# A change to a kernel

A Trainium2 kernel in raw Bass. Each change is traced through the code before it is run; then its result is given, and at the end why.

## The inputs

The reference program's inputs, by name, type and shape:

~~~text
x: float32 [1, 512, 512]
ctx_1024: float32 [1, 8192, 512]
L0_xattn_Wq: float32 [512, 512]
L0_xattn_bq: float32 [512]
L0_xattn_Wk: float32 [512, 512]
L0_xattn_bk: float32 [512]
L0_xattn_Wv: float32 [512, 512]
L0_xattn_bv: float32 [512]
L0_xattn_Wo: float32 [512, 512]
L0_xattn_bo: float32 [512]
L0_attn_mask: int32 [4, 1024]
L0_attn_Wq: float32 [512, 512]
L0_attn_bq: float32 [512]
L0_attn_Wk: float32 [512, 512]
L0_attn_bk: float32 [512]
L0_attn_Wv: float32 [512, 512]
L0_attn_bv: float32 [512]
L0_attn_Wo: float32 [512, 512]
L0_attn_bo: float32 [512]
L0_ffn_router_w: float32 [8, 512]
L0_ffn_router_b: float32 [8]
L0_ffn_expert_weights: float32 [8, 512, 512]
~~~

## The kernel

This version passes the check below. Parts that the changes do not touch are left out, as marked.

~~~python
import math
from contextlib import ExitStack
import numpy as np
import concourse.bass as bass
from concourse import mybir
F32 = mybir.dt.float32
F32R = mybir.dt.float32r
U32 = mybir.dt.uint32
ACT = mybir.ActivationFunctionType
ALU = mybir.AluOpType
AX = mybir.AxisListType
P = 128
S = 512
D = 512
C = D // P
KEYS = 8192
H = 16
HD = D // H
KB = 512
BLOCKS = KEYS // KB
KT = KEYS // P
EPS = 1e-5
QUADS = KT // 4
SLOTS = 32
AHEAD = 8
PV_LAG = 2
UNITS = C * (KEYS // 512)
PARTS = UNITS + 1
BANKS = 3
LOADS = 4
OWNER = "BABABABPBABBABAP"
POOL_QUADS = [q for q in range(QUADS) if OWNER[q] in "AB"]
VEC_QUADS = [q for q in range(QUADS) if OWNER[q] == "A"]
PE_QUADS = [q for q in range(QUADS) if OWNER[q] == "P"]
# ... lines 35 to 52 left out
def project_context(nc, ins, scratch, ident, ones, stacks, maxima, room):
# ... lines 54 to 56 left out
    with ExitStack() as ctx:
        def sb(name, shape, dt=F32):
            return ctx.enter_context(nc.sbuf_tensor(name, shape, dt))
        def sem(name):
            return ctx.enter_context(nc.semaphore(name))
        whi = sb("whi", [P, 2, C, D], F32R)
        wlo = sb("wlo", [P, 2, C, D], F32R)
# ... lines 64 to 74 left out
        bank = [ctx.enter_context(nc.psum_tensor(f"proj{j}", [P, 512], F32)) for j in range(8)]
# ... lines 76 to 158 left out
        def _(pool):
            pool.memset(ident[:, :], 0.0).then_inc(ident_done, 1)
            pool.memset(ones[:, :], 1.0)
            pool.wait_ge(ident_done, 1)
            pool.affine_select(out=ident[:, :], in_=ident[:, :], compare_op=ALU.not_equal, fill=1.0,
                               base=0, pattern=[[-1, P]], channel_multiplier=1).then_inc(ident_done, 1)
            for h in range(2):
                pool.wait_ge(ident_done, 2 + h)
                pool.memset(keys[3 * HD:3 * HD + 1, h, :].bitcast(F32), 1.0).then_inc(ident_done, 1)
# ... lines 168 to 186 left out
            def values_out(b, done, first):
                if not first:
                    act.wait_ge(v_stored, 16 * b)
                for t in range(2):
                    act.wait_ge(proj_done, done + t + 1)
                    act.activation(vout[:, :, t, :], bank[4 + t][:, :].rearrange("p (h d) -> p h d", d=HD),
                                   ACT.Copy).then_inc(va_done, 1)
# ... lines 194 to 248 left out
            def values_out(b, done, first):
                if not first:
                    dve.wait_ge(v_stored, 16 * b)
                for t in range(2, C):
                    dve.wait_ge(proj_done, done + t + 1)
                    dve.tensor_copy(vout[:, :, t, :], bank[2 + t][:, :].rearrange("p (h d) -> p h d", d=HD)).then_inc(vv_done, 1)
# ... lines 255 to 290 left out
            def unit(i, u, t, first):
                b = 2 * i + u
                n = C * b + t
                if t == 0:
                    pe.wait_ge(k_stacked[u], 96 * (i + 1))
                    if first:
                        pe.wait_ge(q_stacked, 16 * 12)
                if not (first and u == 0 and t < 2):
                    pe.wait_ge(part_done, n - 1)
                pe.matmul(bank[6 + t % 2][:, :], q1[0:3 * HD, 0, t * P:(t + 1) * P],
                          keys[0:3 * HD, 0, bass.ds(b * KB, KB)], start=True, stop=True).then_inc(p1_ready, 1)
# ... lines 302 to 306 left out
            def values(b, u, first, tiles=range(C)):
                for t in tiles:
                    if t >= 2:
                        pe.wait_ge(va_done, 2 * b + t - 1)
                    elif not first:
                        pe.wait_ge(vv_done, 2 * (b - 1) + t + 1)
                    for c in range(C):
                        for x, w, n in ((chi, whi, 0), (chi, wlo, 1), (clo, whi, 2)):
                            m = pe.matmul(bank[4 + t % 2][:, :], x[:, u, c, t * P:(t + 1) * P], w[:, 1, c, :],
                                          start=c == 0 and n == 0, stop=c == C - 1 and n == 2)
                    m.then_inc(proj_done, 1)
# ... lines 318 to 370 left out
def pool_adds(q):
    return sum(1 + (OWNER[k] == "B") for k in POOL_QUADS if k <= q) - 1
def vec_adds(q):
    return sum(2 for k in VEC_QUADS if k <= q) - 1
def attend(nc, scratch, ident, ones, stacks, maxima, o_part, den_d):
# ... lines 376 to 378 left out
    with ExitStack() as ctx:
        def sb(name, shape, dt=F32):
            return ctx.enter_context(nc.sbuf_tensor(name, shape, dt))
        def ps(name, shape):
            return ctx.enter_context(nc.psum_tensor(name, shape, F32))
        def sem(name):
            return ctx.enter_context(nc.semaphore(name))
        KS, KM = 3 * HD, 3 * HD + 1
# ... lines 387 to 402 left out
        def _(sp):
            def rows(h):
                return bass.ds(h * HD, HD)
            def load_q(q, q_in, h, u):
                for k, src in enumerate((qhi_d, qhi_d, qlo_d)):
                    sp.dma_start(q[k * HD:(k + 1) * HD, u, :].bitcast(F32), src[rows(h), :]).then_inc(q_in[u], 16)
            def load_keys(h, u, c):
                n = KEYS // LOADS
                for k, src in enumerate((khi_d, klo_d, khi_d)):
                    sp.dma_start(keys[k * HD:(k + 1) * HD, u, c * n:(c + 1) * n].bitcast(F32),
                                 src[rows(h), c * n:(c + 1) * n]).then_inc(keys_in[u][c], 16)
            def load_v(h, u):
                sp.dma_start(vh[:, u].rearrange("p k d -> p (k d)"),
                             v_d[bass.ds(h, 1)].rearrange("h p b n -> p (h b n)")).then_inc(v_in[u], 16)
            def store_den(h, u):
                sp.wait_ge(den_evac, h + 1)
                sp.dma_start(den_d[:, bass.ds(h, 1), :].rearrange("j h n -> j (h n)"),
                             den_sb[0:P:HD, u, :]).then_inc(den_stored, 16)
            for u in range(2):
                load_v(u, u)
            with sp.Fori(0, H // 2 - 1) as i:
                for u in range(2):
                    h = 2 * i + u
                    sp.wait_ge(p1_ready, UNITS * (h + 1))
                    load_q(q1, q1_in, h + 2, u)
                    for c in range(LOADS):
                        sp.wait_ge(score_ready, KT * h + (c + 1) * KT // LOADS)
                        load_keys(h + 2, u, c)
                    load_q(q2, q2_in, h + 2, u)
                    sp.wait_ge(pv_done, QUADS * (h + 1))
                    load_v(h + 2, u)
                    store_den(h, u)
            for h in (H - 2, H - 1):
                store_den(h, h % 2)
            sp.wait_ge(den_stored, 16 * H)
# ... lines 438 to 446 left out
        def _(pe):
            def unit(i, u, h, base, n):
                c, t = n // C, n % C
                per = UNITS // LOADS
                if n % per == 0 and not first_pair(i):
                    pe.wait_ge(keys_in[u][n // per], 48 * i)
                if n == 0:
                    pe.wait_ge(q1_in[u], 48 * i)
                freed = n - free_at(u, n)
                pe.wait_ge(part_done, base + freed - (freed <= 0))
                if n == 2:
                    pe.wait_ge(turn_copied, h)
                pe.matmul(pass1[bank_of(u, n)][:, :], q1[0:KS, u, t * P:(t + 1) * P],
                          keys[0:KS, u, c * 512:(c + 1) * 512], start=True, stop=True).then_inc(p1_ready, 1)
            def turn(u, h):
                pe.wait_ge(part_done, PARTS * (h + 1))
                for t in range(C):
                    m = pe.matmul(pass1[bank_of(1 - u, 2)][0:1, t * P:(t + 1) * P], mx[:, t:t + 1], ident[:, :], start=True, stop=True)
                m.then_inc(turned, 1)
            def scores(i, u, h, base, k, first):
# ... lines 467 to 472 left out
                pe.matmul(score[bank_of(u, k)][:, :], keys[0:KM, u, k * P:(k + 1) * P], q2[0:KM, u, :],
                          start=True, stop=True).then_inc(score_ready, 1)
            def values(i, u, h, q, first):
                if q == 0:
                    pe.wait_ge(v_in[u], 16 * (i + 1))
                    if not first:
                        pe.wait_ge(o_evac, h)
                if q == PE_QUADS[0] and not first:
                    pe.wait_ge(den_evac, h)
                if q in PE_QUADS:
                    for j in range(4):
                        pe.matmul(den_ps[j * HD:(j + 1) * HD, :], ones[:, 0:HD], prob[:, (4 * q + j) % SLOTS, :],
                                  start=q == PE_QUADS[0], stop=j == 3 and q == PE_QUADS[-1])
                for j in range(4):
                    m = pe.matmul(out_ps[j * HD:(j + 1) * HD, :], vh[:, u, 4 * q + j, :], prob[:, (4 * q + j) % SLOTS, :],
                                  start=q == 0, stop=q == QUADS - 1)
                m.then_inc(pv_done, 1)
                if q == QUADS - 1:
                    pe.wait_ge(pool_added, pool_adds(QUADS) * (h + 1))
                    pe.wait_ge(vec_added, vec_adds(QUADS) * (h + 1))
                    for j, part in enumerate((pool_sum[:, u, 0:S], pool_sum[:, u, S:2 * S], vec_sum[:, u, :])):
                        m = pe.matmul(den_ps[j * HD:(j + 1) * HD, :], ones[:, 0:HD], part, start=False, stop=True)
                    m.then_inc(den_done, 1)
            def pair(i, first, last):
                for u in range(2):
                    h = 2 * i + u
                    exps, parts_done = KT * h, [PARTS * (h + d) for d in (1, 2)]
                    for q in range(QUADS):
                        for j, (d, n) in enumerate(units_beside(q)):
                            scores(i, u, h, exps, 4 * q + j, first)
                            if not last or u + d < 2:
                                unit(i + (u + d) // 2, (u + d) % 2, h + d, parts_done[d - 1], n)
                            if n == 1 and not (last and u == 1):
                                turn((u + d - 1) % 2, h + d - 1)
                            if j != 1 or q % 2 == 0:
                                continue
                            for k in (q - 1 - PV_LAG, q - PV_LAG):
                                if k >= 0:
                                    values(i, u, h, k, first and u == 0)
                                elif u == 1:
                                    values(i, 0, h - 1, k + QUADS, first)
                                elif not first:
                                    values(i - 1, 1, h - 1, k + QUADS, False)
            pair(0, True, False)
            with pe.Fori(1, H // 2 - 1) as i:
                pair(i, False, False)
# ... lines 519 to 523 left out
        def _(dve):
            def unit(u, h, base, n):
                dve.wait_ge(p1_ready, base + n + 1)
                if n == 0:
                    dve.wait_ge(part_done, PARTS * h)
                dve.tensor_reduce(parts[:, n % C, n // C:n // C + 1], pass1[bank_of(u, n)][:, :], AX.X, ALU.max).then_inc(part_done, 1)
                if n == UNITS - 1:
                    dve.wait_ge(part_done, PARTS * h + UNITS)
                    dve.wait_ge(turned, h)
                    dve.tensor_reduce(mx[:, :], parts[:, :, :], AX.X, ALU.max).then_inc(part_done, 1)
            def add(u, h, q, j, first):
                total, done = vec_adds(QUADS), vec_adds(q) - 2 + j - 2
                tiles = [prob[:, (4 * q + k) % SLOTS, :] for k in range(4)]
                if q == VEC_QUADS[0]:
                    if j == 2:
                        dve.wait_ge(exp_done, KT * h + 4 * q + 4)
                        if not first:
                            dve.wait_ge(den_done, h - 1)
                        dve.tensor_tensor(vec_sum[:, u, :], tiles[2], tiles[3], ALU.add).then_inc(vec_added, 1)
                    return
                dve.wait_ge(exp_done, KT * h + 4 * q + j + 1)
                dve.wait_ge(vec_added, total * h + done)
                dve.tensor_tensor(vec_sum[:, u, :], tiles[j], vec_sum[:, u, :], ALU.add).then_inc(vec_added, 1)
            def pair(i, first, last):
                for u in range(2):
                    h = 2 * i + u
                    ready = [UNITS * (h + d) for d in (1, 2)]
                    for q in range(QUADS):
                        for j, (d, n) in enumerate(units_beside(q)):
                            if not last or u + d < 2:
                                unit((u + d) % 2, h + d, ready[d - 1], n)
                            if j % 2 and q - 1 in VEC_QUADS:
                                add(u, h, q - 1, 2 + j // 2, first)
            pair(0, True, False)
            with dve.Fori(1, H // 2 - 1) as i:
                pair(i, False, False)
            pair(H // 2 - 1, False, True)
        @block.gpsimd
        def _(pool):
            def add(u, h, q, first):
                total, done = pool_adds(QUADS), pool_adds(q) - 1 - (OWNER[q] == "B")
                two = prob[:, (4 * q) % SLOTS:(4 * q) % SLOTS + 4, :].rearrange("p (a b) n -> p a (b n)", a=2)
                if q == POOL_QUADS[0]:
                    pool.wait_ge(exp_done, KT * h + 4 * q + 4)
                    if not first:
                        pool.wait_ge(den_done, h - 1)
                    pool.tensor_tensor(pool_sum[:, u, :], two[:, 0], two[:, 1], ALU.add).then_inc(pool_added, 1)
                else:
                    for a in range(1 + (OWNER[q] == "B")):
                        pool.wait_ge(exp_done, KT * h + 4 * q + 2 * a + 2)
                        pool.wait_ge(pool_added, total * h + done + a)
                        pool.tensor_tensor(pool_sum[:, u, :], two[:, a], pool_sum[:, u, :], ALU.add).then_inc(pool_added, 1)
            for u in range(2):
                for q in POOL_QUADS:
                    add(u, u, q, True)
            with pool.Fori(1, H // 2) as i:
                for u in range(2):
                    for q in POOL_QUADS:
                        add(u, 2 * i + u, q, False)
        @block.scalar
        def _(act):
            def exponentials(u, h, q, js, first):
                for j in js:
                    k = 4 * q + j
                    if j == 0:
                        ago = SLOTS // 4
                        back, at = (0, q - ago) if q >= ago else (1, q - ago + QUADS)
                        if not (first and u == 0 and back):
                            act.wait_ge(pv_done, QUADS * (h - back) + at + 1)
                            if at in POOL_QUADS:
                                act.wait_ge(pool_added, pool_adds(QUADS) * (h - back) + pool_adds(at))
                            if at in VEC_QUADS:
                                act.wait_ge(vec_added, vec_adds(QUADS) * (h - back) + vec_adds(at))
                    act.wait_ge(score_ready, KT * h + k + 1)
                    act.activation(prob[:, k % SLOTS, :], score[bank_of(u, k)][:, :], ACT.Exp, scale=1.0 / math.sqrt(HD)).then_inc(exp_done, 1)
            def copy_turn(u, h):
                act.wait_ge(turned, h + 1)
                act.activation(q2[KS:KM, u, :], pass1[bank_of(1 - u, 2)][0:1, 0:S], ACT.Copy, scale=-1.0).then_inc(turn_copied, 1)
            def evacuate(u, h, first):
                act.wait_ge(pv_done, QUADS * (h + 1))
                act.activation(o_part[:, bass.ds(h, 1), :].rearrange("p h n -> p (h n)"), out_ps[:, :], ACT.Copy).then_inc(o_evac, 1)
                act.wait_ge(den_done, h + 1)
                if not (first and h == 0):
                    act.wait_ge(den_stored, 16 * h)
                act.activation(den_sb[:, u, :], den_ps[:, :], ACT.Copy).then_inc(den_evac, 1)
            def pair(i, first, last):
                for u in range(2):
                    h = 2 * i + u
                    for q in range(QUADS):
                        exponentials(u, h, q, (0, 1), first)
                        d, n = units_beside(q)[1]
                        if n == 1 and not (last and u == 1):
                            copy_turn((u + d - 1) % 2, h + d - 1)
                        exponentials(u, h, q, (2, 3), first)
                        if q == PV_LAG - 1 and not (first and u == 0):
                            evacuate((u + 1) % 2, h - 1, first)
            pair(0, True, False)
            with act.Fori(1, H // 2 - 1) as i:
                pair(i, False, False)
            pair(H // 2 - 1, False, True)
            evacuate(1, H - 1, False)
def finish(nc, ins, out, ident, ones, o_part, den_d):
    E = ins["experts"].shape[0]
    LINEAR_Q, LINEAR_K, LINEAR_V, LINEAR_O, EXPERTS = 1, 2, 3, 4, 5
    WEIGHTS = EXPERTS + E
    RING = 3
    with ExitStack() as ctx:
        def sb(name, shape, dt=F32):
            return ctx.enter_context(nc.sbuf_tensor(name, shape, dt))
        def sem(name):
            return ctx.enter_context(nc.semaphore(name))
        raw = sb("w_raw", [P, RING, C, D])
        whi = sb("w_high", [P, 2, C, D], F32R)
        wlo = sb("w_low", [P, 2, C, D], F32R)
        x4 = sb("res", [P, C, D])
        xn = sb("xn3", [P, C, D])
        xhi = sb("xnT_high", [P, C, S], F32R)
        xlo = sb("xnT_low", [P, C, S], F32R)
# ... lines 642 to 644 left out
        qT, kT, v, kk = (o_part[:, j * C:(j + 1) * C, :] for j in range(4))
# ... lines 646 to 660 left out
        BR = HD + 1
        brow = sb("bias_split", [BR, 3, D], F32R)
        brow_ones = sb("bias_ones", [BR, P], F32R)
# ... lines 664 to 667 left out
        lgT = sb("logitsT", [E, S])
# ... lines 669 to 677 left out
        coef = sb("coef", [P, C, E])
        coef2 = sb("coef2", [P, C, E])
        bank = [ctx.enter_context(nc.psum_tensor(f"fin{j}", [P, 512], F32)) for j in range(8)]
        consts, den_in, x_in, biases_in = sem("consts"), sem("den_in"), sem("x3_in"), sem("biases_in")
        raw_in = [sem(f"raw_in{j}") for j in range(RING)]
        w_hi, w_lo = sem("w_hi"), sem("w_lo")
# ... lines 684 to 688 left out
        wo_ps, added = sem("wo_ps"), sem("added")
        var_ready, std_ready, xn_ready, xT_ps, xhi_ready, xlo_ready = (sem(n) for n in ("var3", "std3", "xn3_ready", "xT_ps", "xhi_ready", "xlo_ready"))
        qk_ps, neg_ready, elu_parts, qk_ready, v_ps, v_ready, kk_ps, kk_ready = (sem(n) for n in (
            "qk_ps", "neg_ready", "elu_parts", "qk_ready", "v_ps", "v3_ready", "kk_ps", "kk_ready"))
        a_ps, a_ready, lin_ps, lin_out, rec_ready, state_ps, state_ready = (sem(n) for n in (
            "a_ps", "a_ready", "lin_ps", "lin_out", "rec_ready", "state_ps", "state_ready"))
        rt_ps, lgT_ready, logit_ps, negmax, exps, y_ps, y_added, stored = (sem(n) for n in (
            "rt_ps", "lgT_ready", "logit_ps", "negmax", "exps", "y_ps", "y_added", "stored"))
        CONSTS = 1 + 4 + 1 + 4 + 1 + 1 + 3 + 2 + 1 + 2
        block = ctx.enter_context(nc.Block())
        def chunks(a):
            return a.rearrange("(c p) n -> p c n", p=P)
        def tokens(t):
            return slice(t * P, (t + 1) * P)
        @block.sync
        def _(sp):
            weights = [ins[n] for n in ("xWo", "aWq", "aWk", "aWv", "aWo")] + [ins["experts"][e] for e in range(E)]
            def load(w):
                if w >= RING:
                    sp.wait_ge(w_lo, w - RING + 1)
                sp.dma_start(raw[:, w % RING], chunks(weights[w])).then_inc(raw_in[w % RING], 16)
            sp.dma_start(den64[:, :], den_d.rearrange("j h n -> (j h) n")).then_inc(den_in, 16)
            load(0)
            sp.dma_start(cols[:, :, :], ins["bias_cols"]).then_inc(biases_in, 16)
            sp.dma_start(rows[:, :, :], ins["bias_rows"]).then_inc(biases_in, 16)
            sp.dma_start(rbias[:, :], ins["router_b"]).then_inc(biases_in, 16)
            sp.dma_start(rw[:, :, :], chunks(ins["router_wT"])).then_inc(biases_in, 16)
            sp.dma_start(x4[:, :, :], chunks(ins["x"])).then_inc(x_in, 16)
            for w in range(1, WEIGHTS):
                load(w)
            for t in range(C):
                sp.wait_ge(y_added, C * (E - 1) + t + 1)
                sp.dma_start(out[tokens(t), :], x4[:, t, :]).then_inc(stored, 16)
            sp.wait_ge(stored, 16 * C)
        @block.gpsimd
        def _(pool):
            link = Chain(pool, consts)
            link(pool.memset(sel32[:, :], 0.0))
            for j in range(4):
                link(pool.affine_select(out=sel32[:, :], in_=sel32[:, :], compare_op=ALU.not_equal, fill=1.0,
                                        base=-HD * j, pattern=[[-1, HD]], channel_multiplier=1))
            link(pool.memset(sel16[:, :], 0.0))
            for j in range(4):
                link(pool.affine_select(out=sel16[:, :], in_=sel16[:, :], compare_op=ALU.not_equal, fill=1.0,
                                        base=-H * j, pattern=[[-1, H]], channel_multiplier=1))
            link(pool.memset(spread[:, :, :], 0.0))
            sp_v = spread[:, :, :].rearrange("h c (l d) -> h c l d", d=HD)
            link(pool.affine_select(out=sp_v, in_=sp_v, compare_op=ALU.not_equal, fill=1.0,
                                    base=0, pattern=[[-4, C], [-1, 4], [0, HD]], channel_multiplier=1))
            link(pool.memset(brow[:, :, :].bitcast(F32), 0.0))
            link(pool.memset(brow_ones[:, :].bitcast(F32), 1.0))
            link(pool.memset(diag[:, :, :], 1.0))
            d_v = diag[:, :, :].rearrange("p a (j d) -> p a j d", d=HD)
            link(pool.affine_select(out=d_v, in_=d_v, compare_op=ALU.is_ge, fill=0.0,
                                    base=0, pattern=[[0, 4], [-HD, 4], [0, HD]], channel_multiplier=1))
            link(pool.affine_select(out=d_v, in_=d_v, compare_op=ALU.is_ge, fill=0.0,
                                    base=HD - 1, pattern=[[0, 4], [HD, 4], [0, HD]], channel_multiplier=-1))
            link(pool.memset(mask[:, :, :], 1.0))
            link(pool.affine_select(out=mask[:, :, :], in_=mask[:, :, :], compare_op=ALU.is_ge, fill=0.0,
                                    base=0, pattern=[[0, 4], [1, P]], channel_multiplier=-1))
            link(pool.iota(iota[:, :], pattern=[[1, E]], base=0, channel_multiplier=0,
                           allow_small_or_imprecise_dtypes=True))
            def split_low(w):
                pool.wait_ge(w_hi, w + 1)
                pool.tensor_tensor(wlo[:, w % 2], raw[:, w % RING], whi[:, w % 2].bitcast(F32), ALU.subtract).then_inc(w_lo, 1)
            for w in range(EXPERTS + 1):
                split_low(w)
            vlink = Chain(pool, pool_vec)
            for c in range(C):
                pool.wait_ge(lin_out, c + 1)
                pool.wait_ge(rec_ready, c + 1)
                a = att[:, :, tokens(c)]
                vlink(pool.tensor_tensor(a, up[:, c % 2, :].rearrange("p (g n) -> p g n", g=C),
                                         rec[:, c % 2, :].rearrange("p (g n) -> p g n", g=C), ALU.mult))
                pool.wait_ge(ahi_ready, C + c + 1)
                pool.tensor_tensor(alo[:, :, tokens(c)], a, ahi[:, :, tokens(c)].bitcast(F32), ALU.subtract).then_inc(alo_ready, 1)
            for w in range(EXPERTS + 1, WEIGHTS):
                split_low(w)
        @block.tensor
        def _(pe):
            TERMS = ((0, 0), (0, 1), (1, 0))
            def out_projection(t, b, w, row):
                for c in range(C):
                    for n, (i, j) in enumerate(TERMS):
                        pe.matmul(bank[b][:, :], (ahi, alo)[i][:, c, tokens(t)], (whi, wlo)[j][:, w % 2, c, :],
                                  start=c == 0 and n == 0, stop=False)
                pe.matmul(bank[b][:, :], brow_ones[:, :], brow[:, row, :], start=False, stop=True).then_inc(wo_ps, 1)
            def transpose(t, b, n):
                pe.wait_ge(xn_ready, C * n + t + 1)
                for c in range(C):
                    m = pe.transpose(bank[b][:, tokens(c)], xn[:, t, tokens(c)], ident[:, :])
                m.then_inc(xT_ps, 1)
# ... lines 781 to 786 left out
            pe.wait_ge(den_in, 16)
            pe.matmul(bank[0][0:H, :], sel16[:, :], den64[:, :], start=True, stop=True).then_inc(den16_ps, 1)
            pe.wait_ge(rden_ready, 1)
            for g in range(C):
                pe.matmul(bank[g][:, :], spread[:, g, :], rden[:, :], start=True, stop=True).then_inc(spread_ps, 1)
            pe.wait_ge(rows_lo, 1)
            pe.wait_ge(alo_first, C)
            pe.wait_ge(w_lo, 1)
            out_projection(0, 4, 0, 0)
            out_projection(1, 5, 0, 0)
            transpose(0, 0, 0)
            out_projection(2, 6, 0, 0)
            transpose(1, 1, 0)
            out_projection(3, 7, 0, 0)
            transpose(2, 2, 0)
            transpose(3, 3, 0)
            pe.wait_ge(xlo_ready, C)
            for k in range(2):
                w = LINEAR_Q + k
                pe.wait_ge(w_lo, w + 1)
                for g in range(C):
                    for c in range(C):
                        for n, (i, j) in enumerate(TERMS):
                            m = pe.matmul(bank[4 * k + g][:, :], (whi, wlo)[j][:, w % 2, c, tokens(g)], (xhi, xlo)[i][:, c, :],
                                          start=c == 0 and n == 0, stop=c == C - 1 and n == 2)
                    m.then_inc(qk_ps, 1)
            pe.wait_ge(w_lo, LINEAR_V + 1)
            for t in range(C):
                pe.wait_ge(elu_parts, t + 1)
                for c in range(C):
                    for n, (i, j) in enumerate(TERMS):
                        pe.matmul(bank[t][:, :], (xhi, xlo)[i][:, c, tokens(t)], (whi, wlo)[j][:, LINEAR_V % 2, c, :],
                                  start=c == 0 and n == 0, stop=False)
                pe.matmul(bank[t][:, :], brow_ones[:, :], brow[:, 1, :], start=False, stop=True).then_inc(v_ps, 1)
            pe.wait_ge(qk_ready, 2 * C)
            for t in range(C):
                for g in range(C):
                    m = pe.transpose(bank[4 + t][:, tokens(g)], kT[:, g, tokens(t)], ident[:, :])
                m.then_inc(kk_ps, 1)
            def causal_scores(c):
                for l in range(4):
                    r = slice(l * HD, (l + 1) * HD)
                    if c == 0:
                        pe.wait_ge(v_ready, l + 1)
                    else:
                        pe.wait_ge(a_ready, 4 * (c - 1) + l + 1)
                    for g in range(C):
                        m = pe.matmul(bank[l][:, tokens(g)], kT[r, g, tokens(c)], qT[r, g, tokens(c)], start=True, stop=True)
                    m.then_inc(a_ps, 1)
            def sums(c):
                if c == 0:
                    pe.wait_ge(kk_ready, C)
                else:
                    pe.wait_ge(lin_out, c)
                    pe.wait_ge(state_ready, 2 * c)
                pe.wait_ge(a_ready, 4 * (c + 1))
                for g in range(C):
                    for b, w in ((4, v), (5, None)):
                        for l in range(4):
                            lhs = ones[:, 0:HD] if w is None else w[:, c, (4 * g + l) * HD:(4 * g + l + 1) * HD]
                            m = pe.matmul(bank[b][l * HD:(l + 1) * HD, tokens(g)], lhs, masked[:, c % 2, l, tokens(g)],
                                          start=True, stop=c == 0)
                    if c:
                        for j in range(2):
                            m = pe.matmul(bank[4 + j][:, tokens(g)], state[:, j, g, :], qT[:, g, tokens(c)], start=False, stop=True)
                m.then_inc(lin_ps, 1)
                if c < C - 1:
                    for j in range(2):
                        for g in range(C):
                            m = pe.matmul(bank[6 + j][:, tokens(g)], kk[:, c, tokens(g)], (v[:, c, tokens(g)], ones[:, :])[j],
                                          start=c == 0 and g == 0, stop=True, skip_group_check=True)
                        m.then_inc(state_ps, 1)
            def linear_projection(t, b):
                pe.wait_ge(alo_ready, t + 1)
                pe.wait_ge(w_lo, LINEAR_O + 1)
                out_projection(t, b, LINEAR_O, 2)
            causal_scores(0)
            sums(0)
            causal_scores(1)
            sums(1)
            pe.wait_ge(a_ready, 4 * 2)
            linear_projection(0, 3)
            pe.wait_ge(added, C + 1)
            causal_scores(2)
            sums(2)
            linear_projection(1, 3)
            pe.wait_ge(added, C + 2)
            causal_scores(3)
            sums(3)
            pe.wait_ge(a_ready, 4 * C)
            transpose(0, 0, 1)
            linear_projection(2, 3)
            transpose(1, 1, 1)
            pe.wait_ge(state_ready, 2 * (C - 1))
            linear_projection(3, 6)
            transpose(2, 2, 1)
            transpose(3, 7, 1)
            pe.wait_ge(router_lo, 1)
            pe.wait_ge(xlo_ready, 2 * C)
            for c in range(C):
                for n, (i, j) in enumerate(TERMS):
                    m = pe.matmul(bank[7][0:E, :], (rwhi, rwlo)[j][:, c, :], (xhi, xlo)[i][:, c, :],
                                  start=c == 0 and n == 0, stop=c == C - 1 and n == 2)
            m.then_inc(rt_ps, 1)
            n = 0
            for e in range(E):
                w = EXPERTS + e
                pe.wait_ge(w_lo, w + 1)
                for t in range(C):
                    if n >= 7:
                        pe.wait_ge(y_added, n - 6)
                    elif n == 3:
                        pe.wait_ge(added, 2 * C)
                    for c in range(C):
                        for k, (i, j) in enumerate(TERMS):
                            m = pe.matmul(bank[n % 7][:, :], (xhi, xlo)[i][:, c, tokens(t)], (whi, wlo)[j][:, w % 2, c, :],
                                          start=c == 0 and k == 0, stop=c == C - 1 and k == 2)
                    m.then_inc(y_ps, 1)
                    n += 1
                    if n == 1:
                        pe.wait_ge(lgT_ready, 1)
                        for k in range(C):
                            m = pe.transpose(bank[7][:, k * E:(k + 1) * E], lgT[:, tokens(k)], ident[0:E, 0:E])
                        m.then_inc(logit_ps, 1)
        @block.scalar
        def _(act):
            def split_high(w, free=None, count=0):
                act.wait_ge(raw_in[w % RING], 16 * (w // RING + 1))
                if free is not None:
                    act.wait_ge(free, count)
                act.activation(whi[:, w % 2], raw[:, w % RING], ACT.Copy).then_inc(w_hi, 1)
            def root(t, n):
                act.wait_ge(var_ready, C * n + t + 1)
                act.activation(rstd[:, C + t:C + t + 1], rstd[:, t:t + 1], ACT.Sqrt).then_inc(std_ready, 1)
            def transposed(t, b, n):
                act.wait_ge(xT_ps, C * n + t + 1)
                act.activation(xhi[:, :, tokens(t)], bank[b][:, :].rearrange("p (c n) -> p c n", c=C), ACT.Copy).then_inc(xhi_ready, 1)
            split_high(0)
            act.wait_ge(biases_in, 64)
            act.wait_ge(consts, CONSTS)
            act.activation(brow[0:1, :, :], rows[:, :, :], ACT.Copy).then_inc(rows_hi, 1)
            act.activation(rwhi[:, :, :], rw[:, :, :], ACT.Copy).then_inc(router_hi, 1)
            for g in range(C):
                act.wait_ge(spread_ps, g + 1)
                if g >= 2:
                    act.wait_ge(att_mul, g - 1)
                act.activation(tmp[:, g % 2, :], bank[g][:, :], ACT.Copy).then_inc(spread_sb, 1)
            for g in range(C):
                act.wait_ge(att_mul, g + 1)
# ... lines 936 to 939 left out
            transposed(0, 0, 0)
            root(2, 0)
            transposed(1, 1, 0)
            root(3, 0)
            transposed(2, 2, 0)
            transposed(3, 3, 0)
            for n in range(2 * C):
                k, g = n // C, n % C
                if g == 0:
                    split_high(LINEAR_K + k, (wo_ps, qk_ps)[k], C)
                act.wait_ge(neg_ready, n + 1)
                act.activation(tmp[:, n % 2, :], tmp[:, n % 2, :], ACT.Exp).then_inc(act_done, 1)
                act.activation((qT, kT)[k][:, g, :], bank[n][:, :], ACT.Relu, bias=cols[:, 1 + k, g:g + 1]).then_inc(elu_parts, 1)
            split_high(LINEAR_O, qk_ps, 2 * C)
            for t in range(C):
                act.wait_ge(v_ps, t + 1)
                act.activation(v[:, t, :], bank[t][:, :], ACT.Copy).then_inc(v_ready, 1)
            for t in range(C):
                act.wait_ge(kk_ps, t + 1)
                act.activation(kk[:, t, :], bank[4 + t][:, :], ACT.Copy).then_inc(kk_ready, 1)
            split_high(EXPERTS, v_ps, C)
            def sums_out(c):
                act.wait_ge(lin_ps, c + 1)
                if c >= 2:
                    act.wait_ge(ahi_ready, C + c - 1)
                act.activation(down[:, c % 2, :], bank[5][:, :], ACT.Copy, bias=1e-6).then_inc(act_done, 1)
                act.activation(up[:, c % 2, :], bank[4][:, :], ACT.Copy).then_inc(lin_out, 1)
            def high(c):
                act.wait_ge(pool_vec, c + 1)
                act.activation(ahi[:, :, tokens(c)], att[:, :, tokens(c)], ACT.Copy).then_inc(ahi_ready, 1)
            sums_out(0)
            high(0)
# ... lines 972 to 986 left out
            act.wait_ge(rt_ps, 1)
            act.activation(lgT[:, :], bank[7][0:E, :], ACT.Identity, bias=rbias[:, 0:1]).then_inc(lgT_ready, 1)
            act.wait_ge(negmax, 1)
            for t in range(C):
# ... lines 991 to 995 left out
        def _(dve):
            link = Chain(dve, vec)
            def add(t, b, n):
                dve.wait_ge(wo_ps, C * n + t + 1)
                dve.tensor_tensor(x4[:, t, :], bank[b][:, :], x4[:, t, :], ALU.add).then_inc(added, 1)
            def norm(t, n):
                dve.wait_ge(added, C * n + t + 1)
                link(dve.bn_stats(stats[:, t, :], x4[:, t, :]))
                link(dve.bn_aggr(mv[:, t, :], stats[:, t, :]))
                dve.tensor_scalar(rstd[:, t:t + 1], mv[:, t, 1:2], EPS, None, ALU.add).then_inc(var_ready, 1)
                dve.wait_ge(std_ready, C * n + t + 1)
                link(dve.reciprocal(rstd[:, 2 * C + t:2 * C + t + 1], rstd[:, C + t:C + t + 1]))
                if n:
                    dve.wait_ge(xT_ps, C)
                dve.tensor_scalar(xn[:, t, :], x4[:, t, :], mv[:, t, 0:1], rstd[:, 2 * C + t:2 * C + t + 1],
                                  ALU.subtract, ALU.mult).then_inc(xn_ready, 1)
            def transposed_low(t, b, n):
                dve.wait_ge(xhi_ready, C * n + t + 1)
                dve.tensor_tensor(xlo[:, :, tokens(t)], bank[b][:, :].rearrange("p (c n) -> p c n", c=C),
                                  xhi[:, :, tokens(t)].bitcast(F32), ALU.subtract).then_inc(xlo_ready, 1)
            dve.wait_ge(den16_ps, 1)
            dve.reciprocal(rden[:, :], bank[0][0:H, :]).then_inc(rden_ready, 1)
# ... lines 1018 to 1042 left out
            for n in range(2 * C):
                k, g = n // C, n % C
                dve.wait_ge(qk_ps, n + 1)
                if n >= 2:
                    dve.wait_ge(qk_ready, n - 1)
                dve.tensor_scalar(tmp[:, n % 2, :], bank[n][:, :], cols[:, 1 + k, g:g + 1], 0.0, ALU.add, ALU.min).then_inc(neg_ready, 1)
                dve.wait_ge(act_done, n + 1)
                dve.wait_ge(elu_parts, n + 1)
                dst = (qT, kT)[k][:, g, :]
                dve.tensor_tensor(dst, dst, tmp[:, n % 2, :], ALU.add).then_inc(qk_ready, 1)
            def apply_mask(c, l):
                dve.wait_ge(a_ps, 4 * c + l + 1)
                if c >= 2:
                    dve.wait_ge(lin_ps, c - 1)
                dve.tensor_tensor(masked[:, c % 2, l, :], bank[l][:, :], mask[:, :, :].rearrange("p a n -> p (a n)"),
                                  ALU.mult).then_inc(a_ready, 1)
            def invert(c, g):
                dve.wait_ge(act_done, 2 * C + c + 1)
                if c >= 2:
                    dve.wait_ge(pool_vec, c - 1)
                m = dve.reciprocal(rec[:, c % 2, tokens(g)], down[:, c % 2, tokens(g)])
                if g == C - 1:
                    m.then_inc(rec_ready, 1)
            def keep_state(c):
                for j in range(2):
                    dve.wait_ge(state_ps, 2 * c + j + 1)
                    dve.tensor_tensor(state[:, j], bank[6 + j][:, :].rearrange("p (g n) -> p g n", g=C), diag[:, :, :],
                                      ALU.mult).then_inc(state_ready, 1)
# ... lines 1071 to 1074 left out
                apply_mask(1, l)
                invert(0, l)
            keep_state(1)
            add(0, 3, 1)
            for l in range(4):
                apply_mask(2, l)
                invert(1, l)
            keep_state(2)
            norm(0, 1)
            add(1, 3, 1)
            for l in range(4):
                apply_mask(3, l)
                invert(2, l)
            norm(1, 1)
            for l in range(4):
# ... lines 1090 to 1097 left out
            transposed_low(3, 7, 1)
            dve.wait_ge(logit_ps, 1)
            logits = bank[7][:, 0:C * E].rearrange("p (t e) -> p t e", e=E)
            dve.tensor_reduce(small[:, 0, :], logits, AX.X, ALU.max, negate=True).then_inc(negmax, 1)
            dve.wait_ge(exps, C)
            link(dve.reciprocal(small[:, 2, :], small[:, 1, :]))
# ... lines 1104 to 1128 left out
            for e in range(E):
                for t in range(C):
                    dve.wait_ge(y_ps, n + 1)
                    if e:
                        dve.wait_ge(y_added, n - C + 1)
                    dve.scalar_tensor_tensor(x4[:, t, :], bank[n % 7][:, :], coef[:, t, e:e + 1], x4[:, t, :],
                                             ALU.mult, ALU.add).then_inc(y_added, 1)
                    n += 1
def perceiver(nc, ins, out):
    khi_d = nc.dram_tensor("keys_high", (D, KEYS), F32, kind="Internal").ap()
    klo_d = nc.dram_tensor("keys_low", (D, KEYS), F32, kind="Internal").ap()
    qhi_d = nc.dram_tensor("queries_high", (D, S), F32, kind="Internal").ap()
    qlo_d = nc.dram_tensor("queries_low", (D, S), F32, kind="Internal").ap()
    v_d = nc.dram_tensor("values", (H, P, BLOCKS, C * HD), F32, kind="Internal").ap()
    den_d = nc.dram_tensor("denominators", (4, H, S), F32, kind="Internal").ap()
    scratch = (khi_d, klo_d, qhi_d, qlo_d, v_d)
    with ExitStack() as ctx:
        ident = ctx.enter_context(nc.sbuf_tensor("ident", [P, P], F32))
        ones = ctx.enter_context(nc.sbuf_tensor("ones", [P, P], F32))
        o_part = ctx.enter_context(nc.sbuf_tensor("o_part", [P, H, S], F32))
        with ExitStack() as shared:
            keys = shared.enter_context(nc.sbuf_tensor("keys", [P, 2, KEYS], F32R))
            q1 = shared.enter_context(nc.sbuf_tensor("q1", [P, 2, S], F32R))
            q2 = shared.enter_context(nc.sbuf_tensor("q2", [P, 2, S], F32R))
            parts = shared.enter_context(nc.sbuf_tensor("parts", [P, C, UNITS // C], F32))
            mx = shared.enter_context(nc.sbuf_tensor("mx", [P, C], F32))
            maxima = (parts, mx) + tuple(shared.enter_context(nc.semaphore(n)) for n in ("p1_ready", "part_done", "turned", "turn_copied"))
# ... lines 1156 to 1158 left out
def kernel(**inputs):
# ... lines 1160 to 1176 left out
    ins = {k[3:]: nc.dram_tensor(k, v.shape, mybir.dt.from_np(v.dtype), kind="ExternalInput").ap() for k, v in arrays.items()}
    out = nc.dram_tensor("out", (S, D), F32, kind="ExternalOutput").ap()
# ... lines 1179 to 1182 left out
~~~

## The check

Each version is built for the chip and then run in the instruction-level simulator with its race detector on. The run must end, and the outputs must be finite and agree with the reference within bounds. A version can fail by a data race, a semaphore race, a deadlock, NaN or inf, wrong values, a read of memory that it has not written, or a refusal by the build. The simulator fills memory that was never written with NaN and refuses most reads of bytes that still belong to an earlier tile.

## Change 1, to the kernel above

~~~diff
--- before.py
+++ after.py
@@ -504,15 +504,14 @@
                                 unit(i + (u + d) // 2, (u + d) % 2, h + d, parts_done[d - 1], n)
                             if n == 1 and not (last and u == 1):
                                 turn((u + d - 1) % 2, h + d - 1)
-                            if j != 1 or q % 2 == 0:
+                            if j != 1:
                                 continue
-                            for k in (q - 1 - PV_LAG, q - PV_LAG):
-                                if k >= 0:
-                                    values(i, u, h, k, first and u == 0)
-                                elif u == 1:
-                                    values(i, 0, h - 1, k + QUADS, first)
-                                elif not first:
-                                    values(i - 1, 1, h - 1, k + QUADS, False)
+                            if q >= PV_LAG:
+                                values(i, u, h, q - PV_LAG, first and u == 0)
+                            elif u == 1:
+                                values(i, 0, h - 1, q + QUADS - PV_LAG, first)
+                            elif not first:
+                                values(i - 1, 1, h - 1, q + QUADS - PV_LAG, False)
             pair(0, True, False)
             with pe.Fori(1, H // 2 - 1) as i:
                 pair(i, False, False)
@@ -624,7 +623,7 @@
             evacuate(1, H - 1, False)
 def finish(nc, ins, out, ident, ones, o_part, den_d):
     E = ins["experts"].shape[0]
-    LINEAR_Q, LINEAR_K, LINEAR_V, LINEAR_O, EXPERTS = 1, 2, 3, 4, 5
+    LINEAR_V, LINEAR_Q, LINEAR_K, LINEAR_O, EXPERTS = 1, 2, 3, 4, 5
     WEIGHTS = EXPERTS + E
     RING = 3
     with ExitStack() as ctx:
@@ -694,6 +693,7 @@
             "a_ps", "a_ready", "lin_ps", "lin_out", "rec_ready", "state_ps", "state_ready"))
         rt_ps, lgT_ready, logit_ps, negmax, exps, y_ps, y_added, stored = (sem(n) for n in (
             "rt_ps", "lgT_ready", "logit_ps", "negmax", "exps", "y_ps", "y_added", "stored"))
+        Y_BANKS = (4, 5, 0, 1, 2, 3, 6)
         CONSTS = 1 + 4 + 1 + 4 + 1 + 1 + 3 + 2 + 1 + 2
         block = ctx.enter_context(nc.Block())
         def chunks(a):
@@ -702,7 +702,7 @@
             return slice(t * P, (t + 1) * P)
         @block.sync
         def _(sp):
-            weights = [ins[n] for n in ("xWo", "aWq", "aWk", "aWv", "aWo")] + [ins["experts"][e] for e in range(E)]
+            weights = [ins[n] for n in ("xWo", "aWv", "aWq", "aWk", "aWo")] + [ins["experts"][e] for e in range(E)]
             def load(w):
                 if w >= RING:
                     sp.wait_ge(w_lo, w - RING + 1)
@@ -792,51 +792,56 @@
             pe.wait_ge(rows_lo, 1)
             pe.wait_ge(alo_first, C)
             pe.wait_ge(w_lo, 1)
+            def linear_values(t):
+                pe.wait_ge(w_lo, LINEAR_V + 1)
+                pe.wait_ge(xlo_ready, t + 1)
+                pe.wait_ge(added, t + 1)
+                for c in range(C):
+                    for n, (i, j) in enumerate(TERMS):
+                        pe.matmul(bank[4 + t][:, :], (xhi, xlo)[i][:, c, tokens(t)], (whi, wlo)[j][:, LINEAR_V % 2, c, :],
+                                  start=c == 0 and n == 0, stop=False)
+                pe.matmul(bank[4 + t][:, :], brow_ones[:, :], brow[:, 1, :], start=False, stop=True).then_inc(v_ps, 1)
             out_projection(0, 4, 0, 0)
             out_projection(1, 5, 0, 0)
             transpose(0, 0, 0)
             out_projection(2, 6, 0, 0)
             transpose(1, 1, 0)
+            linear_values(0)
             out_projection(3, 7, 0, 0)
             transpose(2, 2, 0)
+            linear_values(1)
             transpose(3, 3, 0)
+            linear_values(2)
+            linear_values(3)
             pe.wait_ge(xlo_ready, C)
             for k in range(2):
                 w = LINEAR_Q + k
                 pe.wait_ge(w_lo, w + 1)
                 for g in range(C):
+                    if k:
+                        pe.wait_ge(v_ready, g + 1)
                     for c in range(C):
                         for n, (i, j) in enumerate(TERMS):
                             m = pe.matmul(bank[4 * k + g][:, :], (whi, wlo)[j][:, w % 2, c, tokens(g)], (xhi, xlo)[i][:, c, :],
                                           start=c == 0 and n == 0, stop=c == C - 1 and n == 2)
                     m.then_inc(qk_ps, 1)
-            pe.wait_ge(w_lo, LINEAR_V + 1)
-            for t in range(C):
-                pe.wait_ge(elu_parts, t + 1)
-                for c in range(C):
-                    for n, (i, j) in enumerate(TERMS):
-                        pe.matmul(bank[t][:, :], (xhi, xlo)[i][:, c, tokens(t)], (whi, wlo)[j][:, LINEAR_V % 2, c, :],
-                                  start=c == 0 and n == 0, stop=False)
-                pe.matmul(bank[t][:, :], brow_ones[:, :], brow[:, 1, :], start=False, stop=True).then_inc(v_ps, 1)
-            pe.wait_ge(qk_ready, 2 * C)
-            for t in range(C):
-                for g in range(C):
-                    m = pe.transpose(bank[4 + t][:, tokens(g)], kT[:, g, tokens(t)], ident[:, :])
-                m.then_inc(kk_ps, 1)
-            def causal_scores(c):
-                for l in range(4):
+            for g in range(C):
+                pe.wait_ge(qk_ready, C + g + 1)
+                for t in range(C):
+                    m = pe.transpose(bank[t][:, tokens(g)], kT[:, g, tokens(t)], ident[:, :])
+            m.then_inc(kk_ps, 1)
+            def causal_scores(c, heads=range(4)):
+                for l in heads:
                     r = slice(l * HD, (l + 1) * HD)
                     if c == 0:
-                        pe.wait_ge(v_ready, l + 1)
+                        pe.wait_ge(kk_ready, l + 1)
                     else:
                         pe.wait_ge(a_ready, 4 * (c - 1) + l + 1)
                     for g in range(C):
                         m = pe.matmul(bank[l][:, tokens(g)], kT[r, g, tokens(c)], qT[r, g, tokens(c)], start=True, stop=True)
                     m.then_inc(a_ps, 1)
             def sums(c):
-                if c == 0:
-                    pe.wait_ge(kk_ready, C)
-                else:
+                if c:
                     pe.wait_ge(lin_out, c)
                     pe.wait_ge(state_ready, 2 * c)
                 pe.wait_ge(a_ready, 4 * (c + 1))
@@ -864,22 +869,39 @@
             sums(0)
             causal_scores(1)
             sums(1)
-            pe.wait_ge(a_ready, 4 * 2)
-            linear_projection(0, 3)
-            pe.wait_ge(added, C + 1)
-            causal_scores(2)
-            sums(2)
-            linear_projection(1, 3)
-            pe.wait_ge(added, C + 2)
-            causal_scores(3)
-            sums(3)
+            for c in range(2, C):
+                causal_scores(c, (0, 1, 2))
+                pe.wait_ge(a_ready, 4 * c)
+                linear_projection(c - 2, 3)
+                pe.wait_ge(added, C + c - 1)
+                causal_scores(c, (3,))
+                sums(c)
+            def expert_tile(n):
+                e, t = n // C, n % C
+                w = EXPERTS + e
+                pe.wait_ge(w_lo, w + 1)
+                pe.wait_ge(xlo_ready, C + (t if e == 0 else C - 1) + 1)
+                if n == 0:
+                    pe.wait_ge(lin_out, C)
+                elif n == 5:
+                    pe.wait_ge(added, 2 * C)
+                elif n >= 7:
+                    pe.wait_ge(y_added, n - 6)
+                for c in range(C):
+                    for k, (i, j) in enumerate(TERMS):
+                        m = pe.matmul(bank[Y_BANKS[n % 7]][:, :], (xhi, xlo)[i][:, c, tokens(t)], (whi, wlo)[j][:, w % 2, c, :],
+                                      start=c == 0 and k == 0, stop=c == C - 1 and k == 2)
+                m.then_inc(y_ps, 1)
             pe.wait_ge(a_ready, 4 * C)
             transpose(0, 0, 1)
             linear_projection(2, 3)
             transpose(1, 1, 1)
+            expert_tile(0)
             pe.wait_ge(state_ready, 2 * (C - 1))
             linear_projection(3, 6)
             transpose(2, 2, 1)
+            expert_tile(1)
+            expert_tile(2)
             transpose(3, 7, 1)
             pe.wait_ge(router_lo, 1)
             pe.wait_ge(xlo_ready, 2 * C)
@@ -888,26 +910,13 @@
                     m = pe.matmul(bank[7][0:E, :], (rwhi, rwlo)[j][:, c, :], (xhi, xlo)[i][:, c, :],
                                   start=c == 0 and n == 0, stop=c == C - 1 and n == 2)
             m.then_inc(rt_ps, 1)
-            n = 0
-            for e in range(E):
-                w = EXPERTS + e
-                pe.wait_ge(w_lo, w + 1)
-                for t in range(C):
-                    if n >= 7:
-                        pe.wait_ge(y_added, n - 6)
-                    elif n == 3:
-                        pe.wait_ge(added, 2 * C)
-                    for c in range(C):
-                        for k, (i, j) in enumerate(TERMS):
-                            m = pe.matmul(bank[n % 7][:, :], (xhi, xlo)[i][:, c, tokens(t)], (whi, wlo)[j][:, w % 2, c, :],
-                                          start=c == 0 and k == 0, stop=c == C - 1 and k == 2)
-                    m.then_inc(y_ps, 1)
-                    n += 1
-                    if n == 1:
-                        pe.wait_ge(lgT_ready, 1)
-                        for k in range(C):
-                            m = pe.transpose(bank[7][:, k * E:(k + 1) * E], lgT[:, tokens(k)], ident[0:E, 0:E])
-                        m.then_inc(logit_ps, 1)
+            for n in range(3, E * C):
+                expert_tile(n)
+                if n == 3:
+                    pe.wait_ge(lgT_ready, 1)
+                    for k in range(C):
+                        m = pe.transpose(bank[7][:, k * E:(k + 1) * E], lgT[:, tokens(k)], ident[0:E, 0:E])
+                    m.then_inc(logit_ps, 1)
         @block.scalar
         def _(act):
             def split_high(w, free=None, count=0):
@@ -940,24 +949,28 @@
             transposed(0, 0, 0)
             root(2, 0)
             transposed(1, 1, 0)
+            def values_out(t):
+                act.wait_ge(v_ps, t + 1)
+                act.activation(v[:, t, :], bank[4 + t][:, :], ACT.Copy).then_inc(v_ready, 1)
+            values_out(0)
             root(3, 0)
             transposed(2, 2, 0)
+            values_out(1)
             transposed(3, 3, 0)
+            split_high(LINEAR_Q, wo_ps, C)
+            values_out(2)
+            values_out(3)
             for n in range(2 * C):
                 k, g = n // C, n % C
                 if g == 0:
-                    split_high(LINEAR_K + k, (wo_ps, qk_ps)[k], C)
+                    split_high(LINEAR_K + k, (v_ps, qk_ps)[k], C)
                 act.wait_ge(neg_ready, n + 1)
                 act.activation(tmp[:, n % 2, :], tmp[:, n % 2, :], ACT.Exp).then_inc(act_done, 1)
                 act.activation((qT, kT)[k][:, g, :], bank[n][:, :], ACT.Relu, bias=cols[:, 1 + k, g:g + 1]).then_inc(elu_parts, 1)
-            split_high(LINEAR_O, qk_ps, 2 * C)
+            act.wait_ge(kk_ps, 1)
             for t in range(C):
-                act.wait_ge(v_ps, t + 1)
-                act.activation(v[:, t, :], bank[t][:, :], ACT.Copy).then_inc(v_ready, 1)
-            for t in range(C):
-                act.wait_ge(kk_ps, t + 1)
-                act.activation(kk[:, t, :], bank[4 + t][:, :], ACT.Copy).then_inc(kk_ready, 1)
-            split_high(EXPERTS, v_ps, C)
+                act.activation(kk[:, t, :], bank[t][:, :], ACT.Copy).then_inc(kk_ready, 1)
+            split_high(EXPERTS, qk_ps, 2 * C)
             def sums_out(c):
                 act.wait_ge(lin_ps, c + 1)
                 if c >= 2:
@@ -1075,14 +1088,16 @@
                 apply_mask(1, l)
                 invert(0, l)
             keep_state(1)
-            add(0, 3, 1)
             for l in range(4):
+                if l == 3:
+                    add(0, 3, 1)
                 apply_mask(2, l)
                 invert(1, l)
             keep_state(2)
             norm(0, 1)
-            add(1, 3, 1)
             for l in range(4):
+                if l == 3:
+                    add(1, 3, 1)
                 apply_mask(3, l)
                 invert(2, l)
             norm(1, 1)
@@ -1131,7 +1146,7 @@
                     dve.wait_ge(y_ps, n + 1)
                     if e:
                         dve.wait_ge(y_added, n - C + 1)
-                    dve.scalar_tensor_tensor(x4[:, t, :], bank[n % 7][:, :], coef[:, t, e:e + 1], x4[:, t, :],
+                    dve.scalar_tensor_tensor(x4[:, t, :], bank[Y_BANKS[n % 7]][:, :], coef[:, t, e:e + 1], x4[:, t, :],
                                              ALU.mult, ALU.add).then_inc(y_added, 1)
                     n += 1
 def perceiver(nc, ins, out):
~~~

### Trace

1. Hunks in order.
 - attend PE `pair`: `values` for one quad per `q` instead of two at odd `q` (prob, vh, out_ps, den_ps, pv_done).
 - finish: weight order becomes Wo, V, Q, K, O. Adds `Y_BANKS`.
 - PE: `linear_values(t)` into bank 4+t, interleaved with out projections. K waits on v_ready. kT transposes go to banks 0-3 with a single kk_ps. `causal_scores` takes `heads`. `linear_projection(c-2, 3)` sits between heads 2 and 3. `expert_tile` 0-2 move earlier.
 - ACT: `values_out` early, splits moved, kk copied from bank t.
 - DVE: add(0) and add(1) move before mask l=3. Expert reads use `Y_BANKS`.

2. Quads. Old q=3 ran k=0,1; new q=2 runs 0, q=3 runs 1, q=15 runs 13. The old q=15 ran 12,13, so 14 and 15 remain for the unseen tail either way. For the next head, q=0 runs 14 and q=1 runs 15. Each quad runs once and pv_done keeps its count.

3. Is prob exponentiated when `values(q-2)` reads it? `values` has no exp_done wait, so cover comes from `scores`, whose wait is left out. At j=1 the score tile issued is 4q+1, and the last tile read is 4q-5. The distance is six tiles, and odd quads already relied on the same one. With `BANKS = 3`, reusing a bank for tile 4q+1 requires a recent exponential, well past 4q-5 if reuse is three back. The exact wait is unseen; nothing printed contradicts it.

4. Does the earlier `values(0)` block? It waits `o_evac >= h` at q=2, j=1. ACT runs `evacuate` at the end of q=1, needing pv_done 16h and den_done h. Both come from values(15), issued at q=1. den_stored 16(h-1) concerns older stores. values(7) waits `den_evac >= h`, which the same evacuation supplies. No cycle.

5. Weight slots. Slot is w%2: Wo 0, V 1, Q 0, K 1, O 0, expert0 1. ACT splits: 2 after wo_ps 4, 3 after v_ps 4, `split_high(LINEAR_K + 1 = 4)` after qk_ps 4, 5 after qk_ps 8. Each frees exactly the slot's last reader. Pool's `split_low(w)` follows w_hi w+1, so wlo inherits these waits. The split of w=1 lies in unseen ACT lines; if it names 1 it matches V. Raw ring: load(3) waits w_lo 1, load(4) 2, load(5) 3, consistent.

6. `linear_values(0)` waits w_lo 2, xlo_ready 1, added 1. Bank 4 was drained by add 0, bank 7 by add 3 for t=3. brow row 1 was already split, covered by rows_lo.
 Deadlock question: out_projection(3) now follows xlo_ready 1. ACT runs transposed(0) before root(2), and transposed(1) before values_out(0), so xhi is available. DVE's order is unseen; a cycle arises only if add(3) precedes transposed_low(0). ACT's printed order (transposed 0, root 2, transposed 1, root 3) suggests low(0) comes first, but does not prove it.
 Given that, values_out(0) needs v_ps 1, then root(3), transposed(2), values_out(1) needs v_ps 2, which is issued before transpose(3), whose xn_ready 4 needs root(3), already ahead on ACT. It advances.

7. Early write of v into o_part. v occupies heads 8-11. ACT writes it after v_ps, and linear_values follows PE's `alo_first` wait of C, so the normalized first attention is complete. PE matmuls complete in program order, as the Trainium skill's TensorE page states, so prior PE reads of o_part are finished. The unseen lines between could hold other readers, but those feed alo_first.

8. K into banks 4-7: `v_ready >= g+1` means ACT has copied bank 4+g. Q into 0-3: xlo_ready 4 means the transposes were drained. V reads in sums(0) are covered by v_ready 4, already waited by PE.

9. kT transposes. g=0 waits qk_ready 5. DVE increments that only after elu_parts 5, so Q banks 0-3 are drained by both engines. kT group g is finished at C+g+1; g=3 waits 8. PE writes banks 0-3 while ACT and DVE use 4-7, so no bank is shared. The one kk_ps increment sits on the last transpose, covering all earlier ones. ACT copies banks 0..3. `kk_ready >= l+1` frees bank l for scores, and l=3 waits 4, so state matmuls in sums(0) read complete kk. The removed wait in sums(0) is thus subsumed. Banks 4-7 are free by qk_ready 8.

10. Chunk c=2: heads 0-2 wait a_ready 5,6,7; PE waits 8, then linear_projection(0) into bank 3. DVE runs masks 0-2 using a_ps 9-11 and inverts needing act_done 2C+2, already sourced by sums(1), then add(0) gives added 5. PE issues head 3 and a_ps 12 releases mask 3. For c=3, masks 0-2 and invert(2, 0) to invert(2, 2) precede add(1). Could ACT hold sums_out(2) behind root(1,1)? The old DVE order ran invert(2) before norm(1), so that would already have locked. alo_ready 2 needs invert(1,3), which precedes it on DVE.

11. Expert banks. n=0 bank 4 waits lin_out 4, incremented after both bank 5 and bank 4 copies; n=1 bank 5 is covered too. n=2 uses bank 0 with xlo_ready 7, past transposed_low(0). n=3 bank 1 and n=4 bank 2 have xlo_ready 8. n=5 bank 3 waits added 8, also covering n=6 bank 6. n=7 returns to bank 4 with y_added 1. DVE indexes identically. Logits stay in bank 7 at n=3, before any y_added wait, so the softmax does not deadlock.

12. expert_tile(0) waits xlo_ready 5 before linear_projection(3, 6). A cycle would come from DVE's add(3) before transposed_low(0,0,1), or from ACT's root(3,1) before transposed(0). Those lines are left out. transpose(0) and transpose(1) are issued before this point, so the inputs are available. expert_tile(1) and (2) need low(1) and low(2) before transpose(3). From PE, norm(3) waits for linear_projection(3), already issued. Slot 1 keeps expert 0's weights until its tiles finish, provided the unseen split waits remain on y_ps.

13. Weighing. Every printed bank, slot and count closes. The riskiest new accesses are the Q-bank reuse by kT transposes, closed by `pe.wait_ge(qk_ready, C + g + 1)`, and expert bank 4, closed by `pe.wait_ge(lin_out, C)`. The remaining risk is a deadlock through unseen DVE ordering around the two early xlo_ready waits. The forecast is a pass.

Verdict before the run: it passes the check (chance of passing: 82 in 100).

### Result

The version passed the check.

## Why change 1 passed

A near version failed with a data race:

~~~text
PsumBankConflict: PSUM bank conflict (core 0): DVE READ(fin2) and the earlier PE WRITE(fin2) both use PSUM bank 2, partitions 0-31, and nothing orders them: the earlier instruction is PE instruction #5517 and engine DVE is only synchronized with PE instructions through #5505.
Prior Instruction I-8053 :  PE Matmult out=[dt.float32@fin2_set:[[512, 128], [1, 512]]] in=[dt.float32r@w_high_set+1536:[[4096, 128], [1, 512]], dt.float32r@xnT_low_set+1536:[[2048, 128], [1, 128]]] start_tensor_calc=False stop_tensor_calc=True tile_size=(128, 128) tile_position=(0, 0)  update:S[y_ps]++1
[cut]
~~~

From that version to this one:

~~~diff
--- before.py
+++ after.py
@@ -1147,5 +1147,5 @@
                     if e:
                         dve.wait_ge(y_added, n - C + 1)
-                    dve.scalar_tensor_tensor(x4[:, t, :], bank[n % 7][:, :], coef[:, t, e:e + 1], x4[:, t, :],
+                    dve.scalar_tensor_tensor(x4[:, t, :], bank[Y_BANKS[n % 7]][:, :], coef[:, t, e:e + 1], x4[:, t, :],
                                              ALU.mult, ALU.add).then_inc(y_added, 1)
                     n += 1
~~~

The expert tiles no longer follow `n % 7` through the banks. PE now writes `bank[Y_BANKS[n % 7]]` with `Y_BANKS = (4, 5, 0, 1, 2, 3, 6)`, so DVE must map n through the same tuple. `dve.wait_ge(y_ps, n + 1)` orders DVE only after tile n, whichever bank is then read.

The near version kept `bank[n % 7]` on DVE. Its message shows the loss: the PE write to fin2 has `xnT_low_set+1536` with 128 columns (c=3, t=0) and `w_high_set+1536` (slot 0), which is tile n=4, since `Y_BANKS[4]` is 2. The DVE read is likely n=2, where `n % 7` is 2 and only `y_ps` 3 is required. DVE's earlier `logit_ps` wait, behind tile 3, likely explains synchronization through #5505; the 12 matmuls of tile 4 then end at #5517. Reads n=0 and n=1 would take banks 0 and 1, holding tiles 2 and 3: ordered, but wrong values (not run to a comparison).

In this version read n=2 goes to bank 0, tile 2's bank. On the PE side, bank 4 is freed by `pe.wait_ge(lin_out, C)`, bank 0 by `xlo_ready` 7, banks 3 and 6 by `added` 8, and reuse by `y_added`. The rule, from message and code, is that a read of a bank must be ordered after another engine's earlier write to the same bank and partition quadrant; the Trainium skill's PSUM page adds that overlap of the two is an error on the chip.

The trace in hindsight. The forecast was right. Step 11 decided it: it maps n=0 to 6 onto banks 4, 5, 0, 1, 2, 3, 6, names each release, and records "DVE indexes identically", the exact point where the near version differs. Steps 3, 5, 6, 7, 10 and 12 lean on left-out lines: the wait in `scores`, the split of weight 1, the DVE and ACT orders around the early `xlo_ready` waits, possible other readers of `o_part`, and the later expert splits. Step 10 also rests partly on the old DVE order. The pass settles in the simulator that these orders neither deadlock nor race; it settles nothing about the chip.

To carry over. When a change replaces a bank rotation such as `n % 7` with a table, check that producer and consumer index through the same table, and recount what frees each bank at its first use, because a semaphore counting tiles orders the reader only with tile n and not with a later tile in the bank it actually reads.
